# A change to a kernel

A Trainium2 kernel in raw Bass. Each change is traced through the code before it is run; then its result is given, and at the end why.

## The inputs

From the reference program:

~~~python
kernel_name = 'mk_gnn_resnorm_d4_gnn_r8_887f20'
~~~

The reference program's inputs, by name, type and shape:

~~~text
x: float32 [1250, 1024]
src: int32 [21250]
dst: int32 [21250]
L0_gnn_qmask: float32 [50, 60, 2]
L0_gnn_W1: float32 [1024, 512]
L0_gnn_b1: float32 [512]
L0_gnn_gate_w: float32 [4, 1024, 1]
L0_gnn_gate_b: float32 [4, 1]
L1_gnn_W_self0: float32 [1024, 1024]
L1_gnn_W_neigh0: float32 [1024, 1024]
L1_gnn_b0: float32 [1024]
L1_gnn_W_self1: float32 [1024, 1024]
L1_gnn_W_neigh1: float32 [1024, 1024]
L1_gnn_b1: float32 [1024]
L2_gnn_W: float32 [1024, 1024]
L2_gnn_a: float32 [1, 2048]
L3_gnn_W: float32 [1024, 1024]
L3_gnn_b: float32 [1024]
~~~

## The kernel

This version passes the check below. Parts that the changes do not touch are left out, as marked.

~~~python
import numpy as np
import concourse.bass as bass
from concourse import mybir
from contextlib import ExitStack
from dataclasses import dataclass
from itertools import accumulate
N, D, E = 1250, 1024, 21250
T = 125
NT = N // T
NC = E // T
HW = 512
PER = E // N
MARGIN = 250
RING = 8
BATCH = 10
HEAD = 4
# ... lines 17 to 22 stand in the diff
KEYS = 42 * NT
WIN = [(max(0, (T * c - MARGIN) // PER), min(N - 1, (T * c + T - 1 + MARGIN) // PER)) for c in range(NC)]
SPAN = [[b for b in range(NB) if BLOCK[b][0] <= hi and lo < BLOCK[b][1]] for lo, hi in WIN]
C_FIRST = [min(c for c in range(NC) if b in SPAN[c]) for b in range(NB)]
C_LAST = [max(c for c in range(NC) if b in SPAN[c]) for b in range(NB)]
X0_AT = [2 * k for k in range(8)]
X_FROM = 16
X_UNITS = 64
X_AT = [X_FROM + u * (NC - X_FROM) // X_UNITS for u in range(X_UNITS)]
X_END = [X_AT[8 * n + 7] for n in range(8)]
@dataclass
class Job:
    kind: str
    d: int = 0
    half: int = 0
# ... lines 38 to 40 left out
class Waiter:
    def __init__(self, eng):
        self.eng, self.seen = eng, {}
    def wait_ge(self, sem, v):
        if v > self.seen.get(id(sem), 0):
            self.eng.wait_ge(sem, v)
            self.seen[id(sem)] = v
# ... lines 48 to 68 left out
JOBS = schedule()
NJ = len(JOBS)
def numbered(*kinds):
    at = [j for j, job in enumerate(JOBS) if job.kind in kinds]
    return at, {j: i for i, j in enumerate(at)}
XJ, XI = numbered("x1", "z", "self")
MJ, MI = numbered("gate", "mean", "att", "kept", "loop")
# ... lines 76 to 79 left out
for _j, _job in enumerate(JOBS):
    if _job.w >= 0:
        LAST_X[_job.w] = _j
FIRST_X = {h: next(j for j, job in enumerate(JOBS) if job.w == h) for h in LAST_X}
NH = len(LAST_X)
def finishes(j):
    job = JOBS[j]
    if job.kind == "gate" and job.layer == 3:
        return 0
    if job.layer == 2 and job.second and job.half == 1:
        return 1
    if job.kind == "kept":
        return 2
    if job.kind == "loop" and job.half == 1:
        return 3
    return None
FJ = [j for j in range(NJ) if finishes(j) is not None]
FI = {j: i for i, j in enumerate(FJ)}
PJ = [j for j, job in enumerate(JOBS) if job.kind in ("gate", "att", "kept", "loop") or job.second]
PI = {j: i for i, j in enumerate(PJ)}
# ... lines 100 to 117 left out
def m_done(j):
    return MCUM[MI[j]]
def z_generation(job):
    if job.kind == "gate":
        return job.layer
    if job.layer in (1, 2):
        return 4 + 2 * (job.layer - 1) + job.half
    return (8 if job.layer == 3 else 10) + job.half
def z_index(job):
    if job.kind == "x1":
        return job.d
    return NT * z_generation(job) + job.d
# ... lines 130 to 132 left out
for _j, _job in enumerate(JOBS):
# ... lines 134 to 139 left out
ATT = [_j for _j, _job in enumerate(JOBS) if _job.kind == "att"]
# ... lines 141 to 156 left out
for _h in range(1, NH):
# ... lines 158 to 161 left out
    elif FIRST_X[_h] - _f <= 5:
# ... lines 163 to 165 left out
        if _slabs[_ring:]:
            SLAB_AT.setdefault(_f + 1, []).extend(_slabs[_ring:])
            LAST_SLABS.add(_f + 1)
# ... lines 169 to 173 left out
def banks():
    idle, had, held, bank, before = list(range(6)), [None] * 6, {}, {}, {}
    for j, job in enumerate(JOBS):
        if job.kind == "x1":
            b = 4 + j % 2
            bank[j], before[j], had[b] = b, had[b], j
            continue
        b = idle.pop(0)
        bank[j], before[j] = b, had[b]
        had[b] = j
        if job.kind in ("mean", "self"):
            other = held.pop(job.d, None)
            if other is None:
                held[job.d] = j
            else:
                idle += [bank[other], b] if JOBS[other].kind == "mean" else [b, bank[other]]
                had[bank[other]] = had[b] = j
        else:
# ... lines 192 to 197 stand in the diff
        PARTNER[_j] = next(i for i, o in enumerate(JOBS) if o.kind in ("mean", "self") and o.kind != _job.kind
                           and (o.d, o.half, o.layer) == (_job.d, _job.half, _job.layer))
W2_AT = {}
for _j, _job in enumerate(JOBS):
    if _job.layer == 1 and _job.half == 0 and (_job.kind == "self" or (_job.kind == "z" and _job.d > 3)):
        W2_AT[_j] = len(W2_AT)
def r_uses():
    of, by, n = {}, {}, 0
    for j, job in enumerate(JOBS):
# ... lines 207 to 213 left out
R_OF, R_BY = r_uses()
# ... lines 215 to 218 left out
def tail_groups():
    of, all_ = {}, [6 + i % 2 for i in range(3 * NT + 1)]
    amid = {}
    for j, job in enumerate(JOBS):
        f = finishes(j)
        if j and finishes(j - 1) == 1:
# ... lines 225 to 232 left out
        elif job.layer == 2 and job.second and job.half == 0 and job.d < 4:
# ... lines 234 to 247 left out
def tail_turn(j):
    return j + 3 + (finishes(j) == 1 and JOBS[j].d >= NT - 2)
TAIL_AT = {}
for _j in range(NT - 3, NJ):
    TAIL_AT.setdefault(tail_turn(_j), []).append(_j)
AMID_AT = {tail_turn(j) + 1: j for j in AMID}
TAIL_FIRST = {j for j in FJ if finishes(j) == 1 or finishes(j) == 0 and j + 3 < LAST_GATE}
def same_bank_before(i):
    return next((k for k in range(i - 1, -1, -1) if GROUP_BANK[k] == GROUP_BANK[i]), None)
STORES = [j for j in range(NJ) if any(w not in ("row", "rows", "wc") for _, w, _ in GROUPS[j])]
WC_GROUPS = [i for j in range(NJ) for i, w, _ in GROUPS[j] if w == "wc"]
STORE = {j: i for i, j in enumerate(STORES)}
def gnn_program(nc, xT, x, es, ed, win, W1, b1, gw, gb, Ws0, Wn0, b0, Ws1, Wn1, bb1, W2, a2, W3, b3, out):
# ... lines 261 to 272 left out
    yl_d = dram("yl_d", (NT, 128, HW), f32)
    ul_d = dram("ul_d", (NT, 128, HW), f32)
    m_d = dram("m_d", (NT, 128, NT * T), f32)
    WHALF = [W1]
    for wn, wsf in ((Wn0, Ws0), (Wn1, Ws1)):
        for f in range(2):
            WHALF += [wn[:, f * HW:(f + 1) * HW], wsf[:, f * HW:(f + 1) * HW]]
    for w in (W2, W3):
        WHALF += [w[:, f * HW:(f + 1) * HW] for f in range(2)]
    COLS3 = ((0, 4), (4, 8), (8, 10))
    ctx = ExitStack()
    with ctx:
        def sb(name, shape, dt, c=None):
            return (c or ctx).enter_context(nc.sbuf_tensor(name, shape, dt))
        def sem(name):
            return ctx.enter_context(nc.semaphore(name))
        te, ve, ac, po, sy = nc.tensor, nc.vector, nc.scalar, nc.gpsimd, nc.sync
        wh = [sb(f"wh{i}", [128, HW], fr) for i in range(NSLOT)]
        wl = [sb(f"wl{i}", [128, HW], fr) for i in range(NSLOT)]
        ws = [sb(f"ws{i}", [128, HW], f32) for i in range(2)]
        xs = [sb(f"xs{i}", [128, 8, T], f32) for i in range(2)]
        xh = [sb(f"xh{i}", [128, 8, T], fr) for i in range(2)]
        XL = [sb(f"xl{i}", [128, 2 * HW], fr) for i in range(2)]
# ... lines 296 to 298 left out
        half = sb("half", [128, 2 * NT], f32)
        DEG = sb("DEG", [T, NT], f32)
        DEG3 = sb("DEG3", [T, NT, 3], f32)
        DD, DR, DT = (sb(f"DD{i}", [T, 2, NT], f32) for i in range(3))
        DIS, D3 = DR[:, 0, :], DR[:, 1, :]
        DEGI = sb("DEGI", [T, NT], f32)
        sm = sb("sm", [128, 16], f32)
        flags = sb("flags", [1, 2], i32)
        WC = sb("WC", [128, 2, 8], f32)
        WP = sb("WP", [128, 2, 2, 8], f32)
        GB = sb("GB", [128, 4], f32)
# ... lines 310 to 315 stand in the diff
        Zl = sb("Zl", [T, NT, HW], fr)
        GF = sb("G", [128, NT, HW], f32)
        G = GF[0:T, :, :]
        GW = sb("GW", [128, 2, D], f32)
        B = sb("B", [128, HW], f32)
        GSF = sb("GSF", [128, D], bf)
        GS, GS2 = GSF[0:T, :], GSF[:, 0:HW]
        Mh = [sb("Mh0", [T, NT, T], fr)]
        Ml = [sb("Ml0", [T, NT, T], fr)]
        TF = [sb(f"Tt{i}", [128, NT * T], f32) for i in range(2)]
# ... lines 326 to 339 left out
        zz = sb("zz", [128, HW], bf, ca)
# ... lines 341 to 345 left out
        Mh += [sb(f"Mh{i}", [T, NT, T], fr) for i in (1, 2)]
        Ml += [sb(f"Ml{i}", [T, NT, T], fr) for i in (1, 2)]
        RF = [sb(f"R{i}", [128, HW], f32) for i in range(4)]
        UF = [sb(f"U{i}", [128, HW], f32) for i in range(2)]
        R, U = [r[0:T, :] for r in RF], [u[0:T, :] for u in UF]
# ... lines 351 to 357 left out
        ZB = [(wh[n][0:T, :], wl[n][0:T, :]) for n in range(NSLOT)] + [(t[0:T, 0:HW], t[0:T, HW:2 * HW]) for t in XL]
        STG = [ws[0][:], ws[1][:]] + [TF[i // 2][:, (i % 2) * HW:(i % 2) * HW + HW] for i in range(4)] + [u[:] for u in UF] + \
            [GW[:, 1, f * HW:(f + 1) * HW] for f in range(2)] + [XB[:, f * HW:(f + 1) * HW] for f in range(2)]
        d_edge, d_gb, d_b = sem("d_edge"), sem("d_gb"), sem("d_b")
        d_stage = [sem(f"d_stage{i}") for i in range(12)]
        d_xs = [sem(f"d_xs{i}") for i in range(2)]
        d_ar = [sem(f"d_ar{i}") for i in range(2)]
        d_t = [sem(f"d_t{i}") for i in range(2)]
        d_m = [sem(f"d_m{i}") for i in range(3)]
        d_r = [sem(f"d_r{i}") for i in range(4)]
        d_gw = [sem(f"d_gw{i}") for i in range(2)]
        d_yl = [sem(f"d_yl{i}") for i in range(2)]
        d_ul = [sem(f"d_ul{i}") for i in range(2)]
        d_a = [sem(f"d_a{i}") for i in range(2)]
        d_at = [sem(f"d_at{i}") for i in range(2)]
        d_xt = [sem(f"d_xt{i}") for i in range(2)]
        d_xo = [sem(f"d_xo{i}") for i in range(2)]
        d_ol = [sem(f"d_ol{i}") for i in range(2)]
        d_or = [sem(f"d_or{i}") for i in range(2)]
        s_pad, s_p, s_zz = sem("s_pad"), sem("s_p"), sem("s_zz")
        s_pool0, s_flag, s_a16, s_ok, s_ol, s_ch, s_ev = (sem(n) for n in (
            "s_pool0", "s_flag", "s_a16", "s_ok", "s_ol", "s_ch", "s_ev"))
        s_deg, s_rstd = sem("s_deg"), sem("s_rstd")
        s_xh, s_xl, s_wh, s_wl = (sem(n) for n in ("s_xh", "s_xl", "s_wh", "s_wl"))
        s_tanh, s_sum, s_leak, s_exp, s_mul = (sem(n) for n in ("s_tanh", "s_sum", "s_leak", "s_exp", "s_mul"))
        s_mh, s_ml, s_half, s_diag = (sem(n) for n in ("s_mh", "s_ml", "s_half", "s_diag"))
        s_mm, s_ms, s_tt, s_te = (sem(n) for n in ("s_mm", "s_ms", "s_tt", "s_te"))
        s_zh, s_zl, s_g, s_post, s_pq = (sem(n) for n in ("s_zh", "s_zl", "s_g", "s_post", "s_pq"))
# ... lines 386 to 391 stand in the diff
        def chain(e, ins):
            own[e] += 1
            ins.then_inc(s_own[e], 1)
        def t_release(q, j):
            if j is None:
                return
            q.wait_ge(s_ml, m_done(j))
            if JOBS[j].kind == "att":
                q.wait_ge(s_half, JOBS[j].d + 1)
# ... lines 401 to 404 left out
        def r_release(q, i):
# ... lines 406 to 412 left out
            elif finishes(j) == 3:
                for i in range(2):
                    q.wait_ge(d_or[i], 16 * (JOBS[j].d + 1))
            elif finishes(j) is not None:
                q.wait_ge(s_xo, FI[j] + 1)
            else:
                q.wait_ge(s_post, PI[j] + 1)
        def r_landed(q, i):
            q.wait_ge(d_r[i % 4], 16 * (i // 4 + 1))
# ... lines 422 to 432 left out
        def z_tile(z):
            g, n = divmod(z, NT)
            return (ZB if g in (1, 3) else ZA)[n]
# ... lines 436 to 438 left out
        def x_stored(q, j):
            i = FI[j]
            q.wait_ge(d_xo[i % 2], 16 * (i // 2 + 1))
        def bank_free(q, j):
            o = BEFORE[j]
            if o is None:
                return
            if JOBS[o].kind == "x1":
                q.wait_ge(s_g, JOBS[o].d + 1)
            elif JOBS[o].kind == "z":
                q.wait_ge(s_zl, z_index(JOBS[o]) + 1)
            else:
                q.wait_ge(s_post, PI[o] + 1)
# ... lines 452 to 474 left out
        def u_free(q, j):
            prev = [o for o in PJ if o < j and (JOBS[o].kind in ("att", "kept", "loop") or JOBS[o].second)]
            if len(prev) < 2:
                for g in range(8, 16):
                    if staging(g) > 5:
                        slab_split(q, g)
            for o in prev[-2:]:
                if JOBS[o].layer == 1 and (o != prev[-1] or JOBS[j].layer != 1):
                    q.wait_ge(s_tt, GROUPS[o][-1][0] + 1)
                q.wait_ge(s_post, PI[o] + 1)
        def sync_program(_):
# ... lines 486 to 490 left out
            def load_bias(src, last):
                if last is not None:
                    q.wait_ge(s_post, PI[last] + 1)
                sy.dma_start(B[:], src.rearrange("(o c) -> o c", o=1).partition_broadcast(128)
                             .rearrange("p o c -> p (o c)")).then_inc(d_b, 16)
            def load_gate(k):
# ... lines 497 to 499 left out
                if k >= 2:
                    q.wait_ge(s_zl, NT)
                    if k == 3:
                        q.wait_ge(s_post, PI[J0[1]])
# ... lines 504 to 508 left out
            def load(j):
# ... lines 510 to 543 left out
                if i >= 2:
# ... lines 545 to 547 left out
                    else:
                        q.wait_ge(s_ml, m_done(o))
# ... lines 550 to 558 left out
            def late(j):
                job = JOBS[j]
                if j == LAST_GATE + 2:
                    q.wait_ge(s_post, PI[J0[3]])
# ... lines 563 to 565 left out
                if j in W2_AT:
# ... lines 567 to 569 left out
                    sy.dma_start(RF[i % 4][:], W2[k * 128:(k + 1) * 128, h * HW:(h + 1) * HW]).then_inc(d_r[i % 4], 16)
# ... lines 571 to 649 left out
        def tensor_program(_):
            q = Waiter(te)
            big = {}
# ... lines 653 to 725 left out
            def build():
# ... lines 727 to 729 left out
                te.matmul(bank[7][0:1, 0:1], sm[0:T, 1:2], ones[0:T, 0:1], start=True, stop=True).then_inc(s_row, 1)
# ... lines 731 to 734 left out
                with nc.body("pe_chunks", valid_engines=[te.engine]):
                    for c in range(NC):
                        if c == NC - HINT:
                            hint = te.mark_branch_hint_location()
# ... lines 739 to 750 left out
                    te.br("pe_counted").branch_hint(hint)
                after, q.seen = q.seen, before
                with nc.body("pe_general", valid_engines=[te.engine]):
                    te.sem_inc(gP, 1)
                    for t in range(NT):
                        for b in range(3 * t, 3 * t + 3):
                            zeroed(b, False)
                            w = NT * (BLOCK[b][1] - BLOCK[b][0])
                            with te.Fori(0, NC) as c:
                                te.wait_ge(gS, 2)
                                te.sem_clear(gS)
                                te.matmul(bank[b % 4][0:T, 0:w], oL[0][:, 0, 0:T], oK[0][:, 0:w], start=False,
# ... lines 763 to 771 left out
                    te.br("pe_counted")
# ... lines 773 to 780 left out
            def m_product(j):
                job, i = JOBS[j], MI[j] % 3
                o = bank[BANK[j]][0:T, :]
                z = NT * z_generation(job)
                bank_free(q, j)
                full = job.kind in ("gate", "att", "kept")
                order = LAST_ORDER if j == LAST_GATE else range(NT)
                for n, s in enumerate(order):
                    part = m_done(j) - (j in MSPLIT and s < blocks_of(j, EARLY).stop)
                    zh, zl = z_tile(z + s)
                    q.wait_ge(s_mh, part)
                    q.wait_ge(s_zh, z + s + 1)
                    q.wait_ge(s_zl, z + s + 1)
                    te.matmul(o, Mh[i][:, s, :], zh, start=(n == 0), stop=False)
                    if full:
                        te.matmul(o, Mh[i][:, s, :], zl, start=False, stop=False)
                        q.wait_ge(s_ml, part)
                        m = te.matmul(o, Ml[i][:, s, :], zh, start=False, stop=(n == NT - 1))
                    else:
                        if s == NT - 1:
                            q.wait_ge(s_ml, part)
                            with te.If(big["v"] > 0):
                                for r in range(NT):
                                    te.matmul(o, Ml[i][:, r, :], z_tile(z + r)[0], start=False, stop=False)
                        m = te.matmul(o, Mh[i][:, s, :], zl, start=False, stop=(s == NT - 1))
                    if j == LAST_GATE and n < NT - 1:
                        m.then_inc(s_ms, 1)
# ... lines 808 to 813 stand in the diff
                if d >= 2:
                    q.wait_ge(s_rs, d - 1)
                q.wait_ge(s_te, 3 * NT + 1 + len(AMID) + sum(1 for o in range(j) for _ in GROUPS[o]))
                for c in range(2):
                    m = te.matmul(bank[6 + d % 2][0:T, 0:1], GW[0:T, d % 2, c * T:(c + 1) * T], ones[0:T, 0:1],
                                  start=(c == 0), stop=(c == 1))
                m.then_inc(s_row, 1)
            def tail(j):
                job = JOBS[j]
                f = finishes(j)
                n = 0
                for i, what, b in GROUPS[j]:
# ... lines 826 to 828 left out
                    if f == 2:
                        q.wait_ge(s_post, PI[next(o for o in PJ if JOBS[o].kind == "att" and JOBS[o].d == NT - 1)] + 1)
# ... lines 831 to 834 left out
                    if what == "row":
                        q.wait_ge(s_post, PI[j] + 1)
                        col = PQ[(job.layer + 1) % 2][0]
                        te.transpose(bank[b][0:T, 0:T], col[:, job.d:job.d + 1].to_broadcast([T, T]), ident[0:T, 0:T]) \
                            .then_inc(s_tt, 1)
                        continue
                    if what == "wc":
                        q.wait_ge(s_wc, 1)
                        a, g = divmod(job.d, 2)
                        for k in range(4):
                            m = te.transpose(bank[b][:, k * 128:(k + 1) * 128],
# ... lines 846 to 848 left out
                    if what == "h":
                        q.wait_ge(s_relu, NT * job.half + job.d + 1)
                        src = U[job.d % 2]
                    else:
                        q.wait_ge(s_xo, FI[j] + 1)
                        src = XO[FI[j] % 2]
                    for k in range(4):
                        m = te.transpose(bank[b][:, k * T:(k + 1) * T], src[:, (4 * n + k) * 128:(4 * n + k + 1) * 128],
                                         ident[0:T, 0:T])
                    n += 1
                    m.then_inc(s_tt, 1)
            build()
            for j in range(NT - 1, NJ + 3):
                if j == J0[0]:
                    q.wait_ge(s_ev, NB)
                if j < NJ:
                    if JOBS[j].kind in ("x1", "z", "self"):
                        x_product(j)
# ... lines 867 to 873 stand in the diff
                    q.wait_ge(s_flag, 3)
                    q.wait_ge(s_g, NT)
                    te.matmul(bank[5][0:1, 0:1], sm[0:T, 3:4], ones[0:T, 0:1], start=True, stop=True).then_inc(s_row, 1)
                if j == J0[0] + 4:
                    q.wait_ge(s_flag, 4)
                    big["v"] = te.value_load(flags[0:1, 1:2], min_val=0, max_val=T)
        def scalar_program(_):
            q = Waiter(ac)
            def slab(g):
                h = g // 8
# ... lines 884 to 889 left out
            def first(j):
# ... lines 891 to 898 left out
                i = MI[j]
# ... lines 900 to 907 left out
                else:
                    a = AI[j]
                    q.wait_ge(d_ar[a % 2], 16 * (a // 2 + 1))
                    if job.kind == "loop":
                        q.wait_ge(s_diag, NT * job.half + job.d + 1)
                    src = Ar[a % 2]
                ac.copy(Mh[i % 3][:], src[:]).then_inc(s_mh, 1)
            def first_part(j, part):
                blocks = blocks_of(j, part)
                if MI[j] >= 3:
                    q.wait_ge(s_mm, MJ[MI[j] - 3] + 1)
                q.wait_ge(s_mul, mul_done(j) if part else mul_early(j))
                ac.copy(Mh[MI[j] % 3][:, blocks, :], Tt[t_slot(j)][:, blocks, :]).then_inc(s_mh, 1)
# ... lines 921 to 953 left out
            def z_upper(i, n, src, scale):
                if scale is None:
                    ac.copy(z_tile(i)[0], src).then_inc(s_zh, 1)
                else:
                    ac.activation(z_tile(i)[0], src, ACT.Copy, scale=scale[:, n:n + 1]).then_inc(s_zh, 1)
            def post(j):
# ... lines 960 to 970 left out
                elif job.layer == 1 and job.second:
                    q.wait_ge(s_post, PI[j] + 1)
                    ac.activation(U[d % 2], U[d % 2], ACT.Relu).then_inc(s_relu, 1)
                elif job.kind in ("att", "kept"):
# ... lines 975 to 978 left out
                    ac.activation(U[0], p, ACT.Relu, scale=RS[:, d:d + 1]).then_inc(s_elu, 1)
                    ac.activation(U[1], p, ACT.Exp, scale=RS[:, d:d + 1]).then_inc(s_elu, 1)
            def apply(j):
# ... lines 982 to 990 left out
                q.wait_ge(s_rstd, i + 1)
# ... lines 992 to 1004 left out
                ac.activation(X[:, HW:D], right, ACT.Identity, bias=m[:, 5:6], scale=m[:, 3:4]).then_inc(s_xo, 1)
                q.wait_ge(s_own["a"], own["a"])
                q.wait_ge(s_xo, i + 1)
                ac.dma_start(x_d[f][JOBS[j].d], XF[i % 2][:]).then_inc(d_xo[i % 2], 16)
            def result(j):
# ... lines 1010 to 1012 left out
                q.wait_ge(s_rstd, FI[j] + 1)
                ac.activation(G[:, d, :], G[:, d, :], ACT.Identity, bias=mv[:, d, 5:6], scale=mv[:, d, 3:4]) \
                    .then_inc(s_xo, 1)
                q.wait_ge(s_xo, FI[j] + 1)
                o = out[d * T:(d + 1) * T, 0:HW]
                ac.dma_start(o[0:120, :], G[0:120, d, :]).then_inc(d_ol[0], 16)
                ac.dma_start(o[120:T, :], G[120:T, d, :]).then_inc(d_ol[1], 16)
            def tail(j):
# ... lines 1021 to 1023 left out
                for i, what, b in GROUPS[j]:
                    q.wait_ge(s_tt, i + 1)
                    if what == "wc":
                        a, g = divmod(job.d, 2)
                        q.wait_ge(s_w2, 16)
                        ac.copy(GW[:, a, g * HW:(g + 1) * HW], bank[b][:]).then_inc(s_te, 1)
# ... lines 1030 to 1051 left out
            def attention_row(j):
# ... lines 1053 to 1056 left out
                ac.copy(PB[:, JOBS[AMID_AT[j]].d, :], bank[b][0:T, 0:T]).then_inc(s_te, 1)
# ... lines 1058 to 1169 left out
        def vector_program(_):
            q = Waiter(ve)
            big = {}
            def mine():
                q.wait_ge(s_own["v"], own["v"])
# ... lines 1175 to 1178 left out
            def second(j):
# ... lines 1180 to 1190 left out
                q.wait_ge(s_mh, m_done(j))
                if job.kind in ("mean", "loop"):
                    M = Ar[AI[j] % 2]
                    with ve.If(big["v"] > 0):
                        ve.tensor_tensor(Ml[i % 3][:], M[:], Mh[i % 3][:].bitcast(f32), ALU.subtract).then_inc(s_ml, 1)
                    with ve.Else():
                        ve.sem_inc(s_ml, 1)
                else:
                    M = Tt[t_slot(j)]
                    ve.tensor_tensor(Ml[i % 3][:], M[:], Mh[i % 3][:].bitcast(f32), ALU.subtract).then_inc(s_ml, 1)
            def second_part(j, part):
                i, blocks = MI[j], blocks_of(j, part)
                q.wait_ge(s_mh, m_done(j) - (part == EARLY))
                ve.tensor_tensor(Ml[i % 3][:, blocks, :], Tt[t_slot(j)][:, blocks, :],
                                 Mh[i % 3][:, blocks, :].bitcast(f32), ALU.subtract).then_inc(s_ml, 1)
            def times(j, part=None):
# ... lines 1207 to 1209 left out
                if job.kind == "gate":
                    q.wait_ge(s_tanh, e_early(j) if part == EARLY else e_done(j))
                    ve.tensor_tensor(t[:, blocks, :], t[:, blocks, :], Ar[a % 2][:, blocks, :], ALU.mult).then_inc(s_mul, 1)
                else:
                    q.wait_ge(s_exp, job.d + 1)
                    ve.scalar_tensor_tensor(t, t, FMAX, Ar[a % 2][:], ALU.min, ALU.mult).then_inc(s_mul, 1)
            def edge(j):
# ... lines 1217 to 1219 left out
                elif job.kind == "loop":
                    a = AI[j]
                    q.wait_ge(d_ar[a % 2], 16 * (a // 2 + 1))
                    ve.tensor_tensor(Ar[a % 2][:, job.d, :], Ar[a % 2][:, job.d, :], ident[0:T, 0:T], ALU.add) \
                        .then_inc(s_diag, 1)
            def leak(j):
                t = Tt[t_slot(j)]
                q.wait_ge(s_sum, JOBS[j].d + 1)
                ve.scalar_tensor_tensor(t, t, 0.1, t, ALU.mult, ALU.max).then_inc(s_leak, 1)
            def row_scale(j):
                d = JOBS[j].d
                q.wait_ge(s_row, 2 + d + 1)
                chain("v", ve.tensor_scalar(RS[:, d:d + 1], bank[6 + d % 2][0:T, 0:1], 1e-5, None, ALU.add))
                mine()
# ... lines 1234 to 1240 left out
            def z_lower(i, n, src, scale):
                zh, zl = z_tile(i)
                q.wait_ge(s_zh, i + 1)
                if scale is None:
                    ve.tensor_tensor(zl, src, zh.bitcast(f32), ALU.subtract).then_inc(s_zl, 1)
                else:
                    ve.scalar_tensor_tensor(zl, src, scale[:, n:n + 1], zh.bitcast(f32), ALU.mult,
                                            ALU.subtract).then_inc(s_zl, 1)
            def gates(i, src, slot, last):
                n = i % NT
                mine()
                if i:
                    q.wait_ge(s_q, i)
                ve.tensor_tensor_reduce(out=GS[:, 0:HW], in0=src, in1=GW[0:T, slot, HW:D], scale=1.0, scalar=0.0,
                                        op0=ALU.mult, op1=ALU.add, accum_out=PQ[slot][1][:, n:n + 1]).then_inc(s_q, 1)
                q.wait_ge(s_q, i + 1)
                ins = ve.tensor_tensor_reduce(out=GS[:, 0:HW], in0=src, in1=GW[0:T, slot, 0:HW], scale=1.0, scalar=0.0,
                                              op0=ALU.mult, op1=ALU.add, accum_out=PQ[slot][0][:, n:n + 1])
                ins.then_inc(last, 1)
            def stats_left(j, left):
                i, d = FI[j], JOBS[j].d
                if i >= NT:
                    q.wait_ge(s_rstd, i - NT + 1)
                mine()
                chain("v", ve.bn_stats(st[:, d, 0:6], left))
            def stats(j, right):
                i, d = FI[j], JOBS[j].d
                m = mv[:, d, :]
                if i >= NT:
                    q.wait_ge(s_xo, i - NT + 1)
                mine()
                chain("v", ve.bn_stats(st[:, d, 6:12], right))
                mine()
                chain("v", ve.bn_aggr(m[:, 0:2], st[:, d, :]))
                mine()
                ve.tensor_scalar(m[:, 2:3], m[:, 1:2], 1e-5, None, ALU.add).then_inc(s_post, 1)
            def apply_right(j):
# ... lines 1278 to 1283 stand in the diff
                i, d = FI[j], JOBS[j].d
                q.wait_ge(s_xo, i + 1)
                q.wait_ge(s_te, WC_GROUPS[-1] + 1)
                if d:
                    q.wait_ge(s_pq, d)
                mine()
                chain("v", ve.tensor_tensor_reduce(out=GS[:], in0=XO[i % 2][:], in1=GW[0:T, 0, :], scale=1.0, scalar=0.0,
                                                   op0=ALU.mult, op1=ALU.add, accum_out=PQ[0][1][:, d:d + 1]))
                mine()
                ve.tensor_tensor_reduce(out=GS[:], in0=XO[i % 2][:], in1=GW[0:T, 1, :], scale=1.0, scalar=0.0,
                                        op0=ALU.mult, op1=ALU.add, accum_out=PQ[0][0][:, d:d + 1]).then_inc(s_pq, 1)
            def post(j):
                job = JOBS[j]
                d = job.d
                p = bank[BANK[j]][0:T, :]
                if job.kind == "x1":
                    z_lower(d, d, G[:, d, :], DIS)
                elif job.kind == "z":
                    z_lower(z_index(job), d, p, D3 if job.layer == 4 else None)
                elif job.kind == "gate":
# ... lines 1304 to 1307 left out
                    ve.scalar_tensor_tensor(G[:, d, :], p, DIS[:, d:d + 1], G[:, d, :], ALU.mult, ALU.add).then_inc(s_g, 1)
                    q.wait_ge(s_g, NT * (k + 1) + d + 1)
                    if k < 3:
                        q.wait_ge(d_gw[(k + 1) % 2], 16 * ((k + 1) // 2 + 1))
                        if PI[j]:
                            q.wait_ge(s_post, PI[j])
                        i = NT * (k + 1) + d
                        gates(i, G[:, d, :], (k + 1) % 2, s_post)
                        z_lower(i, d, G[:, d, :], DIS)
                    else:
                        r = R_OF[j][0]
                        r_landed(q, r)
                        stats_left(j, R[r % 4])
                        stats(j, G[:, d, :])
                elif job.kind in ("mean", "self"):
                    if not job.second:
                        return
                    if finishes(j) is not None:
                        stats_left(j, G[:, d, :])
                    q.wait_ge(s_mm, j + 1)
                    pa, ps = (j, PARTNER[j]) if job.kind == "mean" else (PARTNER[j], j)
                    pa, ps = bank[BANK[pa]][0:T, :], bank[BANK[ps]][0:T, :]
                    q.wait_ge(d_b, 16 * (2 + 2 * (job.layer - 1) + job.half))
                    u = U[d % 2]
                    u_free(q, j)
                    chain("v", ve.scalar_tensor_tensor(u, pa, DEGI[:, d:d + 1], B[0:T, :], ALU.mult, ALU.add))
                    mine()
                    if job.layer == 1:
                        ve.tensor_tensor(u, u, ps, ALU.add).then_inc(s_post, 1)
                        return
                    chain("v", ve.tensor_tensor(u, u, ps, ALU.add))
                    r = R_OF[j][0]
                    r_landed(q, r)
                    mine()
                    if job.half == 0:
                        ve.tensor_tensor(G[:, d, :], u, R[r % 4], ALU.add).then_inc(s_post, 1)
                    else:
                        chain("v", ve.tensor_tensor(R[r % 4], u, R[r % 4], ALU.add))
                        stats(j, R[r % 4])
                elif job.kind in ("att", "kept"):
                    f = job.half
                    if f:
                        stats_left(j, G[:, d, :])
                    q.wait_ge(s_elu, 2 * (NT * f + d) + 2)
                    chain("v", ve.scalar_tensor_tensor(U[0], U[1], 1.0, U[0], ALU.min, ALU.add))
                    r = R_OF[j][0]
                    r_landed(q, r)
                    mine()
                    o = G[:, d, :] if f == 0 else R[r % 4]
                    ins = ve.scalar_tensor_tensor(o, U[0], -1.0, R[r % 4], ALU.add, ALU.add)
                    if f == 0:
                        ins.then_inc(s_post, 1)
                    else:
                        chain("v", ins)
# ... lines 1362 to 1371 stand in the diff
                    r = R_OF[j][0]
                    r_landed(q, r)
                    mine()
                    o = G[:, d, :] if f == 0 else R[r % 4]
# ... lines 1376 to 1381 stand in the diff
            def w2_step(j):
                g, r = W2_AT[j], R_OF[j][0]
                h, k = divmod(g, 8)
                r_landed(q, r)
                if g:
                    q.wait_ge(s_w2, g)
                for i in range(2):
                    q.wait_ge(d_gw[i], 16 * 3)
                    mine()
                    ins = ve.tensor_tensor_reduce(out=GS2[:], in0=RF[r % 4][:], in1=GW[:, i, h * HW:(h + 1) * HW], scale=1.0, scalar=0.0,
                                                  op0=ALU.mult, op1=ALU.add, accum_out=WP[:, h, i, k:k + 1])
                    if i == 0:
                        chain("v", ins)
                    else:
                        ins.then_inc(s_w2, 1)
                if g == 15:
                    q.wait_ge(s_w2, g + 1)
                    mine()
                    ve.tensor_tensor(WC[:], WP[:, 0, :, :], WP[:, 1, :, :], ALU.add).then_inc(s_wc, 1)
            def x1_post(d):
                q.wait_ge(s_mm, d + 1)
                q.wait_ge(d_b, 16)
# ... lines 1404 to 1407 left out
                ve.tensor_tensor(G[:, d, :], bank[BANK[d]][0:T, :], B[0:T, :], ALU.add).then_inc(s_g, 1)
                q.wait_ge(s_g, d + 1)
                gates(d, G[:, d, :], 0, s_p)
            def large():
                mine()
                chain("v", ve.reduce_max(sm[0:T, 2:3], DEG[:], AXX))
                mine()
                ve.tensor_scalar(sm[0:T, 3:4], sm[0:T, 2:3], 4096.0, None, ALU.is_gt).then_inc(s_flag, 1)
            def large_known():
                q.wait_ge(s_row, 2)
                ve.tensor_copy(flags[0:1, 1:2], bank[5][0:1, 0:1]).then_inc(s_flag, 1)
                q.wait_ge(s_flag, 4)
                big["v"] = ve.value_load(flags[0:1, 1:2], min_val=0, max_val=T)
            def prologue():
                ve.memset(zz[:], 0.0).then_inc(s_zz, 1)
                q.wait_ge(d_edge, 48)
                chain("v", ve.tensor_copy(ef[:], ei[:]))
                mine()
                chain("v", ve.tensor_tensor(wt[:, 0, :], wn_[:, 0, :], ef[:, 1, :], ALU.subtract))
                chain("v", ve.tensor_tensor(wt[:, 1, :], ef[:, 1, :], wn_[:, 1, :], ALU.subtract))
                mine()
                chain("v", ve.reduce_max(sm[0:T, 0:1], wt[:].rearrange("p a c -> p (a c)"), AXX))
                mine()
                ve.tensor_scalar(sm[0:T, 1:2], sm[0:T, 0:1], 0.0, None, ALU.is_gt).then_inc(s_flag, 1)
                chain("v", ve.tensor_scalar(hi[:], ef[:, 0, :], 1.0 / T, -62.0 / T, ALU.mult, ALU.add))
                mine()
                chain("v", ve.tensor_scalar(lo[:], hi[:], 12582912.0, None, ALU.add))
                mine()
                chain("v", ve.tensor_scalar(hi[:], lo[:], -12582912.0, None, ALU.add))
                mine()
                q.wait_ge(s_row, 1)
                ve.tensor_copy(flags[0:1, 0:1], bank[7][0:1, 0:1]).then_inc(s_flag, 1)
                chain("v", ve.scalar_tensor_tensor(lo[:], hi[:], -float(T), ef[:, 0, :], ALU.mult, ALU.add))
                chain("v", ve.scalar_tensor_tensor(key[:], ef[:, 1, :], float(NT), hi[:], ALU.mult, ALU.add))
                mine()
                chain("v", ve.tensor_copy(lo16[:], lo[:].unsqueeze(2).to_broadcast([T, NC, 2])))
                chain("v", ve.tensor_tensor(kb[:], key[:], wn_[:, 2, :], ALU.subtract))
                mine()
# ... lines 1446 to 1461 left out
            def build():
# ... lines 1463 to 1486 left out
                with ve.Else():
# ... lines 1488 to 1492 left out
                    for t in range(NT):
                        for b in range(3 * t, 3 * t + 3):
                            w = NT * (BLOCK[b][1] - BLOCK[b][0])
                            with ve.Fori(0, NC) as c:
# ... lines 1497 to 1500 left out
                                ve.tensor_scalar(oK[0][:, 0:w], iot[:, 0:w], float(NT * BLOCK[b][0]), key[:, bass.ds(c, 1)],
                                                 ALU.add, ALU.is_equal).then_inc(gS, 1)
# ... lines 1503 to 1508 left out
                        if t == 8:
                            for d in range(3):
                                z_lower(d, d, G[:, d, :], DIS)
# ... lines 1512 to 1514 left out
                for d in range(3, 5):
                    z_lower(d, d, G[:, d, :], DIS)
# ... lines 1517 to 1521 left out
                for d in range(5, NT - 1):
                    z_lower(d, d, G[:, d, :], DIS)
                x1_post(NT - 1)
            def degrees(u, w):
                q.wait_ge(s_te, at_group(w - 1, 2) + 1)
                chain("v", ve.reduce_sum(DEG[:, u:w], DEG3[:, u:w, :], AXX))
                mine()
                chain("v", ve.tensor_scalar(DD[:, 0, u:w], DEG[:, u:w], 1.0, None, ALU.max))
                chain("v", ve.tensor_scalar(DD[:, 1, u:w], DEG[:, u:w], 1.0, None, ALU.add))
                mine()
# ... lines 1532 to 1536 left out
            for j in range(NT - 1, NJ + 3):
# ... lines 1538 to 1545 left out
                if j - 2 < NJ:
                    after_apply(j - 2)
                if j < NJ and JOBS[j].kind == "att":
# ... lines 1549 to 1555 left out
                    second(z0)
                    for g in range(8, 16):
                        slab(g)
                    second(z1)
                for i in LOAD_AT.get(j, []):
                    if JOBS[i].kind == "loop":
                        edge(i)
                if j in SPLIT_AHEAD:
                    second(j + 3)
                if j + 1 == J0[0]:
# ... lines 1566 to 1572 stand in the diff
                if j + 1 == J0[0]:
                    second_part(j + 1, REST)
                    times(j + 2, EARLY)
                    times(j + 2, REST)
                elif j + 1 in MSPLIT:
                    times(j + 1, REST)
                    times(j + 2, REST)
                    second_part(j + 1, REST)
                if not early:
                    lower(j)
# ... lines 1583 to 1590 left out
        def gpsimd_program(_):
            q = Waiter(po)
            def mine():
                q.wait_ge(s_own["p"], own["p"])
            def rsqrt(o, v, tmp, exponent):
                chain("p", po.tensor_tensor(o, v, exponent, ALU.pow))
                mine()
                chain("p", po.tensor_tensor(tmp, o, o, ALU.mult))
                mine()
                chain("p", po.tensor_tensor(tmp, tmp, v, ALU.mult))
                mine()
                chain("p", po.tensor_scalar(tmp, tmp, -0.5, 1.5, ALU.mult, ALU.add))
                mine()
                return po.tensor_tensor(o, o, tmp, ALU.mult)
            def ahead(j):
# ... lines 1606 to 1609 left out
                r = R_OF[j]
                r_landed(q, r[0])
                if job.layer == 1:
                    r_landed(q, r[1])
                    if d >= 2:
                        q.wait_ge(d_ul[d % 2], 16 * (d // 2))
                    po.tensor_tensor(UF[d % 2][:], RF[r[0] % 4][:], RF[r[1] % 4][:], ALU.add).then_inc(s_pu, 1)
                else:
                    q.wait_ge(s_zl, 3 * NT + d + 1)
                    q.wait_ge(s_post, PI[j] + 1)
                    po.tensor_tensor(G[:, d, :], R[r[0] % 4], G[:, d, :], ALU.add).then_inc(s_pu, 1)
            def second(j):
# ... lines 1622 to 1629 left out
                chain("p", po.tensor_tensor(s, t[:, 0:5, :], t[:, 5:10, :], ALU.add))
                mine()
                chain("p", po.tensor_tensor(s[:, 0:2, :], s[:, 0:2, :], s[:, 2:4, :], ALU.add))
                mine()
                po.tensor_tensor(s[:, 0, :], s[:, 0, :], s[:, 4, :], ALU.add).then_inc(s_half, 1)
            def soon(j):
                if finishes(j) is None:
                    return
                i = FI[j]
                m = mv[:, JOBS[j].d, :]
# ... lines 1640 to 1645 stand in the diff
            def rsqrt_degrees(u, w, n):
                q.wait_ge(s_deg, n)
                rsqrt(DR[:, :, u:w], DD[:, :, u:w], DT[:, :, u:w], half[0:T, :].rearrange("p (a c) -> p a c", a=2)[:, :, u:w]) \
                    .then_inc(s_deg, 1)
            po.iota(iot[:], [[1, KEYS]], base=0, channel_multiplier=0, allow_small_or_imprecise_dtypes=True) \
                .then_inc(s_pool0, 1)
            chain("p", po.memset(ident[:], 0.0))
            mine()
            po.affine_select(out=ident[:], in_=ident[:], compare_op=ALU.not_equal, fill=1.0, base=0,
                             pattern=[[-1, 128]], channel_multiplier=1).then_inc(s_pool0, 1)
            po.memset(ones[:], 1.0).then_inc(s_pool0, 1)
            chain("p", po.memset(half[:], -0.5))
            mine()
            for i, t in enumerate(AF16 + AT16):
                po.memset(t[96:128, :, :], 0.0).then_inc(s_pad, 1)
# ... lines 1661 to 1663 left out
            for j in range(NT - 1, NJ + 3):
                for i in FIRST_AT.get(j, []):
                    second(i)
                if j == J0[0]:
                    build_over(q)
                    q.wait_ge(s_deg, 4)
                    for i, t in enumerate(XF):
                        po.memset(t[96:128, :], 0.0).then_inc(s_pad, 1)
                        q.wait_ge(s_pad, 7 + i)
                if j < NJ:
# ... lines 1674 to 1712 left out
~~~

## The check

Each version is built for the chip and then run in the instruction-level simulator with its race detector on. The run must end, and the outputs must be finite and agree with the reference within bounds. A version can fail by a data race, a semaphore race, a deadlock, NaN or inf, wrong values, a read of memory that it has not written, or a refusal by the build. The simulator fills memory that was never written with NaN and refuses most reads of bytes that still belong to an earlier tile.

## Change 1, to the kernel above

~~~diff
--- before.py
+++ after.py
@@ -17,6 +17,7 @@
 HINT = 30
 PAIRS = (T + 1) // 2
 NSLOT = 8
+PARTS = ((0, HW // 2), (HW // 2, HW))
 CUTS = ((0, 42), (42, 84), (84, 125))
 BLOCK = [(T * b + u, T * b + w) for b in range(NT) for u, w in CUTS]
 NB = len(BLOCK)
@@ -192,6 +193,7 @@
             idle.append(b)
     return bank, before
 BANK, BEFORE = banks()
+LAST_BANKS = (BANK[NJ - 1], BANK[NJ - 3])
 PARTNER = {}
 for _j, _job in enumerate(JOBS):
     if _job.second:
@@ -310,6 +312,7 @@
         PQ = [[sb(f"P{i}", [T, NT], f32), sb(f"Q{i}", [T, NT], f32)] for i in range(2)]
         RS = sb("RS", [T, NT], f32)
         st = sb("st", [T, NT, 12], f32)
+        st4 = sb("st4", [T, 4, 6], f32)
         mv = sb("mv", [T, NT, 6], f32)
         bank = [ctx.enter_context(nc.psum_tensor(f"bank{i}", [128, HW], f32)) for i in range(8)]
         Zh = sb("Zh", [T, NT, HW], fr)
@@ -386,6 +389,8 @@
         s_xr = sem("s_xr")
         s_xo, s_relu, s_rs, s_elu, s_w2, s_wc = (sem(n) for n in ("s_xo", "s_relu", "s_rs", "s_elu", "s_w2", "s_wc"))
         s_row, s_q, s_pu = (sem(n) for n in ("s_row", "s_q", "s_pu"))
+        s_part = sem("s_part")
+        s_root = sem("s_root")
         s_own = {n: sem(f"s_own_{n}") for n in ("v", "a", "p")}
         gS, gP = sem("gS"), sem("gP")
         own = {"v": 0, "a": 0, "p": 0}
@@ -808,6 +813,26 @@
                     if n == 5:
                         attention_row(j)
                 m.then_inc(s_mm, 1)
+            def last_product():
+                j = NJ - 1
+                i, z = MI[j] % 3, NT * z_generation(JOBS[j])
+                bank_free(q, j)
+                q.wait_ge(s_post, PI[NJ - 3] + 1)
+                q.wait_ge(s_mh, m_done(j))
+                q.wait_ge(s_ml, m_done(j))
+                q.wait_ge(s_zh, z + NT)
+                q.wait_ge(s_zl, z + NT)
+                for n, (u, w) in enumerate(PARTS):
+                    o = bank[LAST_BANKS[n]][0:T, u:w]
+                    for s in range(NT):
+                        zh, zl = z_tile(z + s)
+                        te.matmul(o, Mh[i][:, s, :], zh[:, u:w], start=(s == 0), stop=False)
+                        if s == NT - 1:
+                            with te.If(big["v"] > 0):
+                                for r in range(NT):
+                                    te.matmul(o, Ml[i][:, r, :], z_tile(z + r)[0][:, u:w], start=False, stop=False)
+                        m = te.matmul(o, Mh[i][:, s, :], zl[:, u:w], start=False, stop=(s == NT - 1))
+                    m.then_inc(s_part, 1)
             def row_sums(j):
                 d = JOBS[j].d
                 q.wait_ge(s_half, d + 1)
@@ -867,7 +892,10 @@
                     else:
                         if JOBS[j].kind == "att":
                             row_sums(j)
-                        m_product(j)
+                        if j < NJ - 1:
+                            m_product(j)
+                        else:
+                            last_product()
                 for i in TAIL_AT.get(j, []):
                     tail(i)
                 if j == J0[0]:
@@ -1278,6 +1306,35 @@
                 d, r = JOBS[j].d, R[R_OF[j][0] % 4]
                 q.wait_ge(s_rstd, FI[j] + 1)
                 ve.tensor_scalar(r, r, mv[:, d, 3:4], mv[:, d, 5:6], ALU.mult, ALU.add).then_inc(s_xr, 1)
+            def last_post():
+                j = NJ - 1
+                d, r = JOBS[j].d, R_OF[j][0]
+                u = U[d % 2]
+                u_free(q, j)
+                r_landed(q, r)
+                for n, (a, b) in enumerate(PARTS):
+                    p = bank[LAST_BANKS[n]][0:T, :]
+                    q.wait_ge(s_part, n + 1)
+                    chain("v", ve.scalar_tensor_tensor(u[:, a:b], p[:, a:b], D3[:, d:d + 1], B[0:T, a:b], ALU.mult, ALU.add))
+                    mine()
+                    chain("v", ve.scalar_tensor_tensor(R[r % 4][:, a:b], u[:, a:b], 0.0, R[r % 4][:, a:b], ALU.max, ALU.add))
+                    mine()
+                    chain("v", ve.bn_stats(st4[:, 2 + n, :], R[r % 4][:, a:b]))
+                q.wait_ge(s_xo, FI[j] - NT + 1)
+                mine()
+                chain("v", ve.bn_aggr(mv[:, d, 0:2], st4[:]))
+                m = mv[:, d, :]
+                ve.tensor_scalar(m[:, 2:3], m[:, 1:2], 1e-5, None, ALU.add).then_inc(s_post, 1)
+                chain("v", ve.tensor_scalar(m[:, 4:5], m[:, 1:2], 1e-5, -0.5, ALU.add, ALU.mult))
+                apply_right(j - 1)
+                q.wait_ge(s_root, 1)
+                mine()
+                chain("v", ve.tensor_scalar(m[:, 4:5], m[:, 3:4], m[:, 3:4], m[:, 4:5], ALU.mult, ALU.mult))
+                mine()
+                chain("v", ve.tensor_scalar(m[:, 3:4], m[:, 4:5], 1.5, m[:, 3:4], ALU.add, ALU.mult))
+                mine()
+                ve.tensor_scalar(m[:, 5:6], m[:, 0:1], m[:, 3:4], -1.0, ALU.mult, ALU.mult).then_inc(s_rstd, 1)
+                apply_right(j)
             def after_apply(j):
                 if finishes(j) != 1:
                     return
@@ -1362,10 +1419,11 @@
                         stats(j, R[r % 4])
                 elif job.kind == "loop":
                     f = job.half
-                    if f:
-                        stats_left(j, G[:, d, :])
+                    q.wait_ge(d_b, 16 * (6 + f))
+                    if j == NJ - 1:
+                        last_post()
+                        return
                     q.wait_ge(s_mm, j + 1)
-                    q.wait_ge(d_b, 16 * (6 + f))
                     u = U[d % 2]
                     u_free(q, j)
                     chain("v", ve.scalar_tensor_tensor(u, p, D3[:, d:d + 1], B[0:T, :], ALU.mult, ALU.add))
@@ -1376,6 +1434,12 @@
                     ins = ve.scalar_tensor_tensor(o, u, 0.0, R[r % 4], ALU.max, ALU.add)
                     if f == 0:
                         ins.then_inc(s_post, 1)
+                        q.wait_ge(s_post, PI[j] + 1)
+                        if d < NT - 1:
+                            stats_left(FJ[3 * NT + d], G[:, d, :])
+                        else:
+                            for n, (a, b) in enumerate(PARTS):
+                                chain("v", ve.bn_stats(st4[:, n, :], G[:, d, a:b]))
                     else:
                         chain("v", ins)
                         stats(j, R[r % 4])
@@ -1566,7 +1630,7 @@
                     times(j + 1, REST)
                 if j < NJ:
                     post(j)
-                if j - 1 < NJ and finishes(j - 1) == 3:
+                if j < NJ - 1 and finishes(j - 1) == 3:
                     apply_right(j - 1)
                 if j in W2_AT:
                     w2_step(j)
@@ -1640,6 +1704,9 @@
                 if i >= NT:
                     q.wait_ge(s_xo, i - NT + 1)
                 q.wait_ge(s_post, PI[j] + 1)
+                if j == NJ - 1:
+                    po.tensor_tensor(m[:, 3:4], m[:, 2:3], half[0:T, 0:1], ALU.pow).then_inc(s_root, 1)
+                    return
                 chain("p", rsqrt(m[:, 3:4], m[:, 2:3], m[:, 4:5], half[0:T, 0:1]))
                 mine()
                 po.tensor_scalar(m[:, 5:6], m[:, 0:1], m[:, 3:4], -1.0, ALU.mult, ALU.mult).then_inc(s_rstd, 1)
~~~

### Trace

1. Hunks in order.
   - `PARTS` = (0,256),(256,512).
   - `LAST_BANKS` = banks of jobs NJ-1 and NJ-3.
   - `st4` [T,4,6] fp32, 96 bytes per partition.
   - Semaphores `s_part` and `s_root`.
   - `last_product()`: the last job's matmuls in two column halves on two PSUM banks, each half incrementing `s_part`.
   - The tensor loop calls it for j = NJ-1.
   - `last_post()`: vector work on u, R, st4, mv[:, 9, :], then `s_post`, `s_rstd`, `apply_right`.
   - The loop branch of `post`: `stats_left` leaves the half-1 path, the `d_b` wait moves up, and the half-0 path gains statistics.
   - The call of `apply_right(j - 1)` is narrowed to j < NJ-1.
   - Pool `soon`: for the last job only a pow with `s_root`.

2. Constants and space. `st4` adds 96 bytes, so growth is small. The last job is taken as "loop", half 1, d = 9, which `last_post` assumes by using D3 and `FI[j] - NT`. With four finishing families of NT = 10, FI is 39 there and `FJ[3 * NT + d]` is FJ[30+d], the half-1 loop job of tile d. For d = 0, 5 and 8 that gives FJ[30], FJ[35] and FJ[38], and `stats_left` uses JOBS[...].d = d, matching G[:, d, :].

3. Do the two PSUM banks clash with a reader? Loop jobs pop the front of six banks and append the bank again, so NJ-1, NJ-2 and NJ-3 sit on three different banks. `bank_free(q, j)` covers the first. For the second, `q.wait_ge(s_post, PI[NJ - 3] + 1)` follows the vector read of job NJ-3, whose u computation is chained and waited by `mine()` before `stats` posts. Each half starts its own group with `start=(s == 0)` in its own bank, so neither clears the other's written bits in mid-accumulation. Half 0 is read after `s_part` 1 while the tensor engine writes the other bank. The collision question closes on the two distinct banks.

4. Are operands ready in `last_product`? `s_mh` and `s_ml` are waited to m_done(j), and `s_zh` and `s_zl` to z+10, so all ten z tiles are present. When s = 9, the conditional Ml matmuls come before the final stopping matmul. The slices are 125 partitions by 256 columns. `s_mm` no longer reaches NJ. Its printed wait for this job, `q.wait_ge(s_mm, j + 1)`, is placed after the early return. `first_part` waits only for earlier users. Any wait in omitted lines cannot be checked.

5. Half-0 statistics. After the G write increments `s_post`, `q.wait_ge(s_post, PI[j] + 1)` orders the write before bn_stats. `stats_left` also waits `s_rstd` for i-NT+1, so for d = 0, i = 30 and the value is 21. For d = 9, two bn_stats go to st4 slots 0 and 1 from G columns 0:256 and 256:512. These are chained, so any later `mine()` covers them.

6. The part loop of `last_post`.
   - n = 0: wait `s_part` 1, write u[:, 0:256], `mine()`, write R[:, 0:256], `mine()`, bn_stats to st4 slot 2.
   - n = 1: wait `s_part` 2, then the same on 256:512 into slot 3. The new u range is disjoint from what slot 2's bn_stats reads.
   - B is guarded by the moved `d_b` wait of 16*7. R is guarded by `r_landed`. All four st4 slots are written before use, and `mine()` stands in front of the aggregation.

7. Next, the aggregation and its consumers. The lines are `chain("v", ve.bn_aggr(mv[:, d, 0:2], st4[:]))`, then `m = mv[:, d, :]`, then `ve.tensor_scalar(m[:, 2:3], m[:, 1:2], 1e-5, None, ALU.add).then_inc(s_post, 1)`. bn_aggr writes mean and variance at columns 0 and 1; the next vector instruction reads column 1. Is there a wait between them? The only statement between is the Python assignment. `chain` only attaches an increment of `s_own["v"]`; the wait comes from `mine()`, and none stands here. In the existing `stats`, the same pair has `mine()` between bn_aggr and the tensor_scalar.

8. Could engine order close this? The Trainium skill on VectorE says the DRAIN does not make a same-engine read-after-write safe: with no semaphore between two consecutive DVE instructions, a small [P,1] statistic used as a scalar operand was measured stale. Here the read is of a [T,1] tensor operand, again of bytes the preceding instruction just wrote. No `s_post`, `s_xo` or `s_part` wait covers it, because the last one, `q.wait_ge(s_xo, FI[j] - NT + 1)`, stands before bn_aggr. The write to and read of mv[:, 9, 1] are therefore unordered.

9. The following line, `chain("v", ve.tensor_scalar(m[:, 4:5], m[:, 1:2], 1e-5, -0.5, ALU.add, ALU.mult))`, reads the same column, still with no wait after bn_aggr. The first `mine()` certain from the printed text is after `q.wait_ge(s_root, 1)`, too late for both reads. Column 4 is written while Pool only reads column 2 and writes column 3, so that pair is disjoint.

10. Remaining places. Pool waits `s_post` PI[j]+1 before pow, writes m3 and increments `s_root`; the vector waits for it before using m3. With y the pow result, column 4 becomes y*y*(-0.5v), and column 3 becomes (that+1.5)*y, a Newton step, with waits between. `s_rstd` gets 39 from Pool, and `apply_right(j - 1)` waits for 39 before the vector's fortieth increment, so the two incrementers are ordered. Column 5 is finished before `apply_right(j)` by its `s_rstd` wait of 40. The narrowed call skips only j = NJ-1 and NJ, and `last_post` makes both calls itself.

11. Weighing. Banks, parts, counts and the Newton step hold on the printed lines. The read of the variance directly after bn_aggr is unordered on every schedule. Wrong values could follow from a stale variance, but the race detector would meet the unordered pair first. The forecast is a data race on mv[:, 9, 1:2] between bn_aggr and the tensor_scalar that posts.

Verdict before the run: it fails with a data race (chance of passing: 4 in 100).

### Result

The version failed with a data race.

~~~text
RaceCondition: Single-core race (core 0)
READ(mv) without proper synchronization with prior op WRITE(mv) which is DVE instruction #1404, but this READ is only synchronized with DVE instructions through #1403.
Prior Instruction I-13998 : DVE BNStatsAggregate wait:S[s_own_v]>=307 out=[dt.float32@mv_set+54:[[60, 125], [1, 2]]] in=[dt.float32@st4_set:[[24, 125], [1, 24]]]  update:S[s_own_v]++1
Current Instruction I-13999 : DVE TensorScalarPtr out=[dt.float32@mv_set+56:[[60, 125], [1, 1]]] in=[dt.float32@mv_set+55:[[60, 125], [1, 1]], 0.00001] op0=AluOpType.add reverse0=False op1=AluOpType.bypass reverse1=False apply_transpose=False is_tensor_scalar_addr=False is_scalar_tensor_tensor=False is_tensor_tensor_scan=False negate_second_output=False  update:S[s_post]++1
~~~

## Trying a fix

Steps 7 to 9 found it: DVE instruction #1404 is `ve.bn_aggr(mv[:, d, 0:2], st4[:])`, the READ(mv) at mv_set+55 is I-13999, which posts `s_post`, and it is synchronized only through #1403. A `mine()` after bn_aggr covers both reads of column 1.

~~~diff
--- before.py
+++ after.py
@@ -1324,4 +1324,5 @@
                 mine()
                 chain("v", ve.bn_aggr(mv[:, d, 0:2], st4[:]))
+                mine()
                 m = mv[:, d, :]
                 ve.tensor_scalar(m[:, 2:3], m[:, 1:2], 1e-5, None, ALU.add).then_inc(s_post, 1)
~~~

The added `mine()` waits for the `s_own` increment that bn_aggr itself carries, so both tensor_scalar instructions read a finished variance. It changes no count and needs no space, and no other engine has to act first, so it brings no deadlock. What remains is a second fault behind the first one: a wait on `s_mm` for the last job in left-out lines, or an unordered pair in the later Newton step, whose printed waits look complete. Chance of passing: 88 in 100.

The patched version passed the check.

The run confirms that the race is gone and that no second fault stops this version in the simulator; it was not run on a chip. The patch cures the fault, because both readers of the variance now start after the aggregation has completed. It gives up no part of the change, and the only overlap lost is one that the data dependence forbids. The printed lines show no other place to mend.

## Why change 1 failed

A vector instruction that reads what an earlier vector instruction wrote needs, between the two, a wait that covers that writer's completion or an explicit drain. The rule comes from the message and from the Trainium skill's VectorE page, by which the DRAIN does not make a same-engine read-after-write safe. That page measured stale reads for a `[P,1]` scalar operand and for the tail of a tile, so a chip may be exposed too, though this exact pair was not run on one. Before the change, the last job took its statistics through `stats`, whose `mine()` stands between the two instructions.

The trace in hindsight. The forecast was right. Step 7 decided it by finding the missing wait, step 8 tied it to the skill's rule, and step 9 named the second unordered reader. The pass of the patched version bears out, for the simulator, what steps 3, 5, 6 and 10 concluded over the two banks, the half-0 statistics, the part loop and the `s_rstd` order. Step 4 left waits on `s_mm` in omitted lines open, and the pass shows that none of them stops the run. Step 2 took the last job as a loop job of half 1 and tile 9; the offset in the message agrees with the tile.

To carry over. When a vector sequence is rewritten beside an older one, check that each instruction reading an earlier one's result, whether or not it is the very next, has between them a wait that covers the writer's completion, or an explicit drain; an attached increment and queue order do not supply it.
